# A change to a kernel

A Trainium2 kernel in raw Bass. Each change is traced through the code before it is run; then its result is given, and at the end why.

## The inputs

From the reference program:

~~~python
kernel_name = 'mk_macaron_d1_jaxref_r8_efb70e'
_drawn_inputs = setup_inputs
def setup_inputs(seed: int=0):
    np.random.seed(seed)
    _w = jnp.asarray
    def _L0_attn_setup():
        import jax, jax.numpy as jnp
        import numpy as np
        B, S, D_IN, D_OUT = (4, 256, 128, 128)
        key = jax.random.key(seed)
        k1, k2, k3, k4 = jax.random.split(key, 4)
        scale = 1.0 / np.sqrt(D_IN)
        return {'x': jax.random.normal(k1, (B, S, D_IN), dtype=jnp.float32), 'W_q': jax.random.normal(k2, (D_IN, D_OUT), dtype=jnp.float32) * scale, 'W_k': jax.random.normal(k3, (D_IN, D_OUT), dtype=jnp.float32) * scale, 'W_v': jax.random.normal(k4, (D_IN, D_OUT), dtype=jnp.float32) * scale}
    _L0_attn_in = _L0_attn_setup()
    def _L0_ffn_setup():
        import jax, jax.numpy as jnp
        import numpy as np
        BLOCK = 16
        _GRID = jnp.array([0.0, 0.5, 1.0, 1.5, 2.0, 3.0, 4.0, 6.0], dtype=jnp.float32)
        _MID = jnp.array([0.25, 0.75, 1.25, 1.75, 2.5, 3.5, 5.0], dtype=jnp.float32)
        def fp4_quant_dequant(x):
            shape = x.shape
            xb = x.reshape(shape[:-1] + (shape[-1] // BLOCK, BLOCK))
            scale = jnp.max(jnp.abs(xb), axis=-1, keepdims=True) / 6.0
            scale = jnp.maximum(scale, jnp.float32(1e-12))
            xn = xb / scale
            idx = jnp.searchsorted(_MID, jnp.abs(xn))
            q = _GRID[idx] * jnp.sign(xn) * scale
            return q.reshape(shape)
        def fp4_linear(x, w):
            xq = fp4_quant_dequant(x)
            wq = fp4_quant_dequant(w)
            return jnp.einsum('bsk,nk->bsn', xq, wq)
        key = jax.random.key(seed)
        k1, k2, k3, k4 = jax.random.split(key, 4)
        H, I = (128, 352)
        x = jax.random.normal(k1, (4, 512, H), dtype=jnp.float32)
        w_gate = jax.random.normal(k2, (I, H), dtype=jnp.float32) * 0.02
        w_up = jax.random.normal(k3, (I, H), dtype=jnp.float32) * 0.02
        w_down = jax.random.normal(k4, (H, I), dtype=jnp.float32) * 0.02
        return {'x': x, 'w_gate': w_gate, 'w_up': w_up, 'w_down': w_down}
    _L0_ffn_in = _L0_ffn_setup()
    _d = {'L0_attn_x': _L0_attn_in['x'], 'L0_attn_W_q': _L0_attn_in['W_q'], 'L0_attn_W_k': _L0_attn_in['W_k'], 'L0_attn_W_v': _L0_attn_in['W_v'], 'L0_ffn_w_gate': _L0_ffn_in['w_gate'], 'L0_ffn_w_up': _L0_ffn_in['w_up'], 'L0_ffn_w_down': _L0_ffn_in['w_down']}
    _x0 = _d['L0_attn_x']
    _d['L0_attn_x'] = jax.random.normal(jax.random.fold_in(jax.random.key(seed), 1), (8, 512, 128), dtype=_x0.dtype)
    del _x0
    return _d
def setup_inputs(seed=0):
    import zlib
    import numpy as np
    out = dict(_drawn_inputs(seed))
    spreads = {}
    factors = {'L0_ffn_w_gate': 5.753, 'L0_ffn_w_up': 5.591, 'L0_ffn_w_down': 5.614}
    for name, (base, spread) in spreads.items():
        noise = np.random.default_rng([zlib.crc32(name.encode()), seed]).standard_normal(out[name].shape)
        drawn = base * np.exp(spread * noise) if base else spread * noise
        out[name] = jnp.asarray(drawn.astype(out[name].dtype))
    for name, factor in factors.items():
        out[name] = (out[name] * factor).astype(out[name].dtype)
    return out
~~~

## The kernel

This version passes the check below. Parts that the changes do not touch are left out, as marked.

~~~python
from contextlib import ExitStack
import concourse.bass as bass
from concourse import mybir
F32 = mybir.dt.float32
BF16 = mybir.dt.bfloat16
ALU = mybir.AluOpType
ACT = mybir.ActivationFunctionType
AX = mybir.AxisListType
P = 128
BLOCK = 16
EPS = 1e-5
LEAST_SCALE = 1e-12
ROUND_SQUARE = 0.19 * 2.0 ** 22
ROUND_BASE = 1.125 * 2.0 ** 22
TIE_DOWN = 1.0 + 2.0 ** -21
def macaron_kernel(nc, x, W_q, W_k, W_v, w_gate, w_up, w_down, out):
    B, SEQ, D = x.shape
    F = w_gate.shape[0]
    T = SEQ // P
    NB = D // BLOCK
    FB = F // BLOCK
    FC = -(-F // P)
    FLAST = F - (FC - 1) * P
    WR = 88
# ... lines 25 to 30 stand in the diff
    with ExitStack() as ctx:
        def sb(name, shape, dt=F32):
            return ctx.enter_context(nc.sbuf_tensor(name, shape, dt))
        def bank(name):
            return ctx.enter_context(nc.psum_tensor(name, [P, 512], F32))
        def sem(name):
            return ctx.enter_context(nc.semaphore(name))
        resid = sb("resid", [P, B * T, D])
        ident = sb("ident", [P, P])
# ... lines 40 to 46 left out
        w_raw = [sb("w_gate_raw", [P, WC * D]), sb("w_up_raw", [P, WC * D]), sb("w_down_raw", [P, F])]
        w_amax = sb("w_amax", [P, 3, WC * NB])
        w_nscale = sb("w_nscale", [P, 3, WC * NB])
# ... lines 50 to 56 stand in the diff
        wdT = sb("wdT", [P, FC, D])
        qkv_raw = sb("qkv_raw", [P, 3, P])
        qkT = sb("qkT", [P, 2, P])
        w_qk = sb("w_qk", [P, P])
        w_value = qkv_raw[:, 2, :]
# ... lines 62 to 97 left out
        b_g = ctx.enter_context(nc.psum_tensor("b_g", [P, 2, 512], F32))
        b_u = ctx.enter_context(nc.psum_tensor("b_u", [P, 2, 512], F32))
        b_s = ctx.enter_context(nc.psum_tensor("b_s", [P, 2, 512], F32))
        b_d = bank("b_d")
        s_x0 = sem("x0_loaded")
        s_x1 = sem("x1_loaded")
        s_x2 = sem("x_rest_loaded")
        s_w = [sem("w_gate_loaded"), sem("w_up_loaded"), sem("w_down_loaded")]
# ... lines 106 to 112 stand in the diff
        s_wsq = sem("w_sq_ready")
        s_wq4 = sem("w_q4_ready")
        s_wT = sem("w_transposed")
        s_wcopy = sem("w_copied")
# ... lines 117 to 119 left out
        s_qkc = sem("w_qk_copied")
# ... lines 121 to 123 left out
        s_xinv = sem("x_inv_ready")
# ... lines 125 to 127 left out
        s_xsum = sem("x_sum_done")
# ... lines 129 to 165 left out
        s_hq_dve = sem("last_hq_by_vector")
# ... lines 167 to 172 stand in the diff
                self.mean_var = sb(f"{name}_mean_var", [P, T, 2])
# ... lines 174 to 187 left out
        def steps(step, first, last):
            for k in range(first, last + 1):
                step(k, k)
        def loop(eng, step, first, last, unroll):
            with eng.Fori(first, last + 2 - unroll, unroll) as i:
                for u in range(unroll):
# ... lines 194 to 265 stand in the diff
            attend(B - 1, B - 1, (0,))
# ... lines 267 to 270 left out
            weights("table for feed-forward")
# ... lines 272 to 278 stand in the diff
        def pair(k):
# ... lines 280 to 282 left out
        def rows_to_scale(base, b, k, new_rows):
# ... lines 284 to 287 left out
        def rows_to_normalise(base, b, k, new_rows):
            if base == 0:
                return (b + 2, k % 2) if new_rows and seq(k + 2) else None
            m = AHEAD + k // 2
            return (m, m % 2) if k >= 0 and k % 2 == 0 and m < B else None
# ... lines 293 to 308 stand in the diff
            sp.wait_ge(s_before_last, 1)
            sp.dma_start(out_v[:, (B - 2) * T:(B - 1) * T, :], tiles(B - 2)).then_inc(s_out, 16)
            sp.wait_ge(s_ffn, 2 * B - 2)
            sp.dma_start(out_v[:, (B - 3) * T:(B - 2) * T, :], tiles(B - 3)).then_inc(s_out, 16)
            for part, (t, n) in enumerate(((0, 2), (2, 1), (3, 1))):
                at = (B - 1) * T + t
                sp.wait_ge(s_last, part + 1)
                sp.dma_start(out_v[:, at:at + n, :], resid[:, at:at + n, :]).then_inc(s_out, 16)
            sp.wait_ge(s_out, 16 * (B + 2))
# ... lines 318 to 325 stand in the diff
            g.memset(eps[:, :], EPS).then_inc(s_const, 1)
            g.memset(ident[:, :], 0.0).then_inc(s_const, 1)
            g.memset(ident_b[:, :], 0.0).then_inc(s_const, 1)
            g.memset(causal[:, :], 0.0).then_inc(s_const, 1)
            g.memset(hq[:, :, :, F:], 0.0).then_inc(s_const, 1)
            pool.wait_ge(s_const, 8)
            for m in (ident, ident_b):
                g.affine_select(out=m[:, :], in_=m[:, :], compare_op=ALU.not_equal, fill=1.0, base=0,
                                pattern=[[-1, P]], channel_multiplier=1).then_inc(s_const, 1)
# ... lines 335 to 352 stand in the diff
                    w_quotient(m)
                elif piece == "rescale":
                    w_rescale(m)
# ... lines 356 to 382 left out
            def x_add_magic(n):
                pool.wait_ge(s_xmagic, n + 1)
                pool.wait_ge(s_xgrid, n)
                g.tensor_tensor(x_sum[:, :], x_magic[:, :], x_v4[:, :], ALU.add).then_inc(s_xsum, 1)
# ... lines 387 to 406 left out
            def h_rescale(n, j, start, some=(0, 1)):
# ... lines 408 to 411 left out
                for t in some:
                    g.tensor_tensor(hq[:, j, t, 0:F].rearrange("p (n k) -> p n k", k=BLOCK),
                                    h_ngrid[:, j, t * F:(t + 1) * F].rearrange("p (n k) -> p n k", k=BLOCK),
                                    h_nscale[:, j, t * FB:(t + 1) * FB].unsqueeze(2)
                                    .to_broadcast([P, FB, BLOCK]), ALU.mult).then_inc(s_hq, 1)
            def add_down(b):
                pool.wait_ge(s_dout, b + 1)
# ... lines 419 to 425 stand in the diff
                    if 0 in parts:
                        if not start and k == B + 1:
                            h_rescale(2 * g - 3, 1, False, (0,))
                            add_down(b - 4)
                        elif pair(2 * k - 3):
                            h_rescale(2 * g - 3, 1, start and k == 2)
                        if x1:
                            pool.wait_ge(s_xsum, base + x1[0])
                            x_quotient(base + x1[0], x1[1])
                        if not start and k == B:
                            last_h_quotient(2 * g - 1)
                        elif pair(2 * k - 1):
                            h_quotient(2 * g - 1, 1)
                    if 1 in parts:
                        if x1 and not start:
                            x_add_magic(base + x1[0])
                        if x2:
                            inv_std(ffn_norm, base + x2[0], False)
                        if pair(2 * k - 2):
                            h_rescale(2 * g - 2, 0, start and k == 1)
                    if 2 in parts:
                        if x1:
                            if start:
                                pool.wait_ge(s_xT, x1[0] - 1)
                            x_rescale(base + x1[0], xq[:, x1[1], :, :] if start
                                      else late_xq[:, bass.ds(x1[0] * T, T), :])
                        if pair(2 * k):
                            h_quotient(2 * g, 0)
                        if seq(k - 2) and not start and k < B - 1:
                            add_down(b - 2)
                return step
            def att_step(b, k, parts=range(T)):
# ... lines 458 to 467 left out
                if ahead(k - 3) and 3 in parts:
                    pool.wait_ge(s_xsum, B + b - 3)
                    x_quotient(B + b - 3, (k - 3) % 2)
                if ahead(k - 4) and 3 in parts:
                    x_rescale(B + b - 4, late_xq[:, bass.ds((b - 4) * T, T), :])
            def rows(base):
# ... lines 474 to 485 stand in the diff
                        x_rescale(m, xq[:, m % 2, :, :])
                return part
            run_layers(pool, ffn(0), rows(0), att_step, ffn(B), rows(B), weights)
        @block.scalar
        def _(act):
# ... lines 491 to 510 stand in the diff
                for t in some:
                    last = s.activation(xn[:, par, t, :], resid[:, bass.ds(b * T + t, 1), :], ACT.Identity,
                                        bias=ffn_norm.nmean_rstd[:, t:t + 1], scale=ffn_norm.rstd[:, t:t + 1])
                if some[-1] == T - 1:
                    last.then_inc(ffn_norm.s_rows, 1)
            def x_scales(n):
                act.wait_ge(s_xb, 2 * n + 2)
                act.wait_ge(s_xq, n)
                s.activation(x_nscale[:, :].rearrange("p (a c) -> p a c", c=3), x_down_scale[:, :, 0:3], ACT.Copy,
                             scale=-1.0 / TIE_DOWN).then_inc(s_xscale, 1)
            def h_scales(n, j, start):
                act.wait_ge(s_hmath, 2 * n + 2)
                if not start:
                    act.wait_ge(s_hq, 2 * n - 2)
                s.activation(h_nscale[:, j, :], h_down_scale[:, j, :], ACT.Copy, scale=-1.0 / TIE_DOWN).then_inc(s_hns, 1)
            def x_square(n):
                act.wait_ge(s_xv, n + 1)
                s.activation(x_sq[:, :], x_v4[:, :], ACT.Square, scale=ROUND_SQUARE ** 0.5).then_inc(s_xsq, 1)
            def x_square_in_bank(n):
                act.wait_ge(s_xv, n + 1)
                act.wait_ge(s_xqT, n)
                act.wait_ge(s_xgrid, n)
                s.activation(b_x[:, :], x_v4[:, :], ACT.Square, scale=ROUND_SQUARE ** 0.5).then_inc(s_xmagic, 1)
            def x_round_number(n, squares):
                act.wait_ge(s_xsq, squares)
                act.wait_ge(s_xgrid, n)
                s.activation(x_magic[:, :], x_sq[:, :], ACT.Identity, bias=round_base[:, :]).then_inc(s_xmagic, 1)
            def x_copy(n, par, start):
# ... lines 539 to 541 left out
                s.activation(xqT[:, par, :], b_x[:, :], ACT.Copy).then_inc(s_xqT, 1)
            def silu(n, j, start):
# ... lines 544 to 546 left out
                s.activation(sg[:, j, :, :], b_g[:, :, 0:F], ACT.Silu).then_inc(s_silu, 1)
# ... lines 548 to 554 stand in the diff
                    act.wait_ge(s_hgrid, n)
                s.activation(b_s[:, :, 0:F], h_v4[:, j, :].rearrange("p (t f) -> p t f", t=2), ACT.Square,
                             scale=ROUND_SQUARE ** 0.5).then_inc(s_hsq, 1)
            def last_h_square(n):
                for t in range(2):
                    act.wait_ge(s_hv, n + 1 + t)
                    s.activation(b_u[:, t, 0:F], h_v4[:, 1, t * F:(t + 1) * F], ACT.Square,
                                 scale=ROUND_SQUARE ** 0.5).then_inc(s_hsq, 1)
            def h_copy(n, start):
                for t in range(2):
# ... lines 565 to 567 left out
                    s.activation(hqT[:, t, :], b_g[:, t, 0:FC * P], ACT.Copy).then_inc(s_hqT, 1)
            def ffn_finish(n, b, signal):
                act.wait_ge(s_down, 4 * n + 4)
                s.activation(tiles(b), b_d[:, :].rearrange("p (t d) -> p t d", t=T), ACT.Copy).then_inc(signal, 1)
            def down_copy(n):
                act.wait_ge(s_down, 4 * n + 4)
# ... lines 574 to 580 stand in the diff
                    if 0 in parts:
                        if pair(2 * k - 1):
                            h_scales(2 * g - 1, 1, start and k == 1)
                        if x1:
                            x_scales(base + x1[0])
                        if seq(k):
                            silu(2 * g, 0, start and k == 0)
                        if x1:
                            if start:
                                x_square_in_bank(x1[0])
                            else:
# ... lines 592 to 598 stand in the diff
                            last_h_square(2 * g - 1)
                        elif pair(2 * k - 1):
                            h_square(2 * g - 1, 1, "rounded")
                        if seq(k):
                            silu(2 * g + 1, 1, start and k == 0)
# ... lines 604 to 611 stand in the diff
                            ffn_finish(g - 2, b - 2, s_before_last)
                        elif pair(2 * k - 3) and k < B:
# ... lines 614 to 620 stand in the diff
                            h_square(2 * g, 0, "rounded" if k > 0 else "weights" if start else "scores")
                return step
            def weights(piece, m=0):
                if piece == "table for feed-forward":
                    act.wait_ge(s_table, 1)
                    load_table(ACT.Silu)
                elif piece == "square":
# ... lines 628 to 638 stand in the diff
                act.wait_ge(s_pT, n + 1)
                if not first:
                    act.wait_ge(s_o, n - 1)
                w = (i + 1) * P
                s.activation(probsT[:, i % 2, 0:w], b_u[:, i % 2, 0:w], ACT.Copy).then_inc(s_pTc_act, 1)
            def att_step(b, k, parts=range(T)):
                for i in parts:
# ... lines 646 to 655 left out
                    if seq(k + 1):
                        nxt = (k + 1) % 2
                        if i == 0:
# ... lines 659 to 662 left out
                            s.activation(anT[:, nxt, :], b_x[:, :], ACT.Copy).then_inc(s_anTc, 1)
                        if i == 1:
                            act.wait_ge(s_aq, b + 2)
                            s.activation(aqT[:, nxt, :], b_x[:, :], ACT.Copy).then_inc(s_aqT, 1)
                        if i == 3:
# ... lines 668 to 670 left out
                            s.activation(av[:, nxt, :, :], b_x[:, :].rearrange("p (t d) -> p t d", t=T),
                                         ACT.Copy).then_inc(s_av, 1)
                    if i in (2, 3) and seq(k):
                        probs_copy(n - 1, i - 1, k == 0 and i == 2)
# ... lines 675 to 681 stand in the diff
                    if i == 2 and ahead(k - 2):
                        x_normalise(B + b - 2, b - 2, k % 2, (2, 3))
            def rows(base):
                def part(m, stage):
                    if stage == "transpose":
                        x_copy(base + m, m % 2, base + m < 2)
                    elif base > 0:
                        return
                    elif stage == "normalise":
# ... lines 691 to 700 stand in the diff
        def _(dve):
            v = nc.vector
            v.memset(x_amax[:, T * NB:T * NB + 1], 1.0).then_inc(s_xpad, 1)
            def blocks(ap):
# ... lines 705 to 730 stand in the diff
                    dve.wait_ge(norm.s_rstd, 2 * n)
                for t in range(T):
                    last = v.bn_stats(norm.stats[:, t, :], resid[:, bass.ds(b * T + t, 1), :])
                last.then_inc(norm.s_stats, 1)
            def mean_variance(norm):
                for t in range(T):
                    last = v.bn_aggr(norm.mean_var[:, t, :], norm.stats[:, t, :])
                last.then_inc(norm.s_mean_var, 1)
# ... lines 739 to 742 left out
            def x_down(n):
                dve.wait_ge(s_xb, 2 * n + 1)
                dve.wait_ge(s_xscale, n)
                v.tensor_scalar(x_down_scale[:, :, 0:3], x_amax[:, :].rearrange("p (a c) -> p a c", c=3),
                                TIE_DOWN / 6.0, LEAST_SCALE, ALU.mult, ALU.max).then_inc(s_xb, 1)
# ... lines 748 to 773 left out
            def x_take_magic(n):
                dve.wait_ge(s_xsum, n + 1)
                dve.wait_ge(s_xq, n)
                v.tensor_tensor(x_ngrid[:, :], x_magic[:, :], x_sum[:, :], ALU.subtract).then_inc(s_xgrid, 1)
            def x_add_square(n):
                dve.wait_ge(s_xmagic, n + 1)
                dve.wait_ge(s_xgrid, n)
                v.scalar_tensor_tensor(x_sum[:, :], b_x[:, :], ROUND_BASE, x_v4[:, :],
                                       ALU.add, ALU.add).then_inc(s_xsum, 1)
            def x_take_square(n):
                dve.wait_ge(s_xsum, n + 1)
                dve.wait_ge(s_xq, n)
                v.scalar_tensor_tensor(x_ngrid[:, :], b_x[:, :], ROUND_BASE, x_sum[:, :],
                                       ALU.add, ALU.subtract).then_inc(s_xgrid, 1)
# ... lines 788 to 814 left out
            def finish_last():
                for done, bank, t, n in ((8 * B - 2, b_d[:, 0:2 * P], 0, 2), (8 * B - 1, b_x[:, 0:P], 2, 1),
                                         (8 * B, b_s[:, 0, 0:P], 3, 1)):
                    at = (B - 1) * T + t
                    dve.wait_ge(s_down, done)
# ... lines 820 to 826 stand in the diff
                    if 0 in parts:
                        if pair(2 * k - 1):
                            hidden(2 * g - 1, 1)
                        if x1:
# ... lines 831 to 855 left out
                    if 2 in parts:
# ... lines 857 to 874 left out
                        if seq(k) and (start or k < B - 1):
# ... lines 876 to 883 stand in the diff
                dve.wait_ge(s_pT, n + 1)
                if not first:
                    dve.wait_ge(s_o, n - 1)
                w = (i + 1) * P
                v.tensor_copy(probsT[:, i % 2, 0:w], b_u[:, i % 2, 0:w]).then_inc(s_pTc_dve, 1)
            def add_mixed(b, par):
# ... lines 890 to 895 left out
                last.then_inc(s_att, 1)
# ... lines 897 to 941 left out
            def rows(base):
                def part(m, stage):
# ... lines 944 to 950 left out
                    elif stage == "scales":
# ... lines 952 to 954 left out
# ... lines 955 to 961 stand in the diff
        def _(pe):
            t_ = nc.tensor
            pe.wait_ge(s_const, 11)
            def w_transpose(m):
# ... lines 966 to 983 stand in the diff
                elif piece == "qk product":
                    pe.wait_ge(s_qkTc, 1)
                    t_.matmul(b_d[:, 0:P], qkT[:, 0, :], qkT[:, 1, :], start=True, stop=True).then_inc(s_qk, 1)
# ... lines 987 to 990 left out
            def x_transpose(n, rows, start):
# ... lines 992 to 994 left out
                for t in range(T):
                    last = t_.transpose(b_x[:, t * P:(t + 1) * P], rows(t), ident[:, :])
                last.then_inc(s_xT, 1)
            def gate(n, j, g, par, bank):
# ... lines 999 to 1005 stand in the diff
                    if bank == "copied":
                        pe.wait_ge(s_hqT, 2 * n - 7 + t)
                    elif bank == "attention":
                        pe.wait_ge(s_att, B - 1 + t)
                    c = 2 * j + t
# ... lines 1011 to 1025 stand in the diff
                    if last_pair and t == 1:
# ... lines 1027 to 1031 left out
                    for c in range(FC):
                        last = t_.transpose(b_g[:, t, c * P:(c + 1) * P], hq[:, j, t, c * P:(c + 1) * P], ident[:, :])
                    last.then_inc(s_hT, 1)
            def down(n, j, g, b, k, start):
# ... lines 1036 to 1042 stand in the diff
                        pe.wait_ge(s_before_last, 1)
                    elif j == 0 and t == 0:
# ... lines 1045 to 1053 left out
                    for c in range(FC):
                        r = P if c < FC - 1 else FLAST
                        last = t_.matmul(at, hqT[0:r, t, c * P:(c + 1) * P], wdT[0:r, c, :],
                                         start=not start and not before_last and c == 0,
# ... lines 1058 to 1064 stand in the diff
                    if 0 in parts:
                        if seq(k):
                            gate(2 * g, 0, g, k % 2, first_bank if k == 0 else "silu" if k == 1 else "copied")
                    if 1 in parts:
                        if seq(k):
                            up(2 * g, 0, k % 2, start and k == 0)
                        if pair(2 * k - 3):
                            h_transpose(2 * g - 3, 1, False, seq(k), not start and k == B + 1)
                        if seq(k):
                            gate(2 * g + 1, 1, g, k % 2, "silu" if k < 2 else "copied")
                        if not start and k == B - 1:
                            up(2 * g + 1, 1, k % 2, False)
                        if pair(2 * k - 3):
                            down(2 * g - 3, 1, g - 2, b - 2, k - 2, start)
                        if seq(k) and (start or k < B - 1):
# ... lines 1080 to 1086 stand in the diff
                            down(2 * g - 2, 0, g - 1, b - 1, k - 1, start)
                return step
            def scores(n, i, par, b, first):
# ... lines 1090 to 1119 left out
            def att_step(b, k, parts=range(T)):
                nxt = (k + 1) % 2
                for i in parts:
# ... lines 1123 to 1142 left out
                    if seq(k + 1):
                        if i == 0:
# ... lines 1145 to 1147 left out
                            for t in range(T):
                                last = t_.transpose(b_x[:, t * P:(t + 1) * P], an[:, t, :], ident[:, :])
                            last.then_inc(s_anT, 1)
                        if i == 1:
                            pe.wait_ge(s_anTc, b + 2)
                            t_.matmul(b_x[:, :], w_qk[:, :], anT[:, nxt, :], start=True, stop=True).then_inc(s_aq, 1)
                        if i == 2:
                            pe.wait_ge(s_aqT, b + 2)
                            for t in range(T):
                                last = t_.matmul(b_x[:, t * P:(t + 1) * P], anT[:, nxt, t * P:(t + 1) * P], w_value,
                                                 start=True, stop=True)
                            last.then_inc(s_avp, 1)
# ... lines 1160 to 1166 stand in the diff
                last_ffn(b, k, new_rows, parts)
            def rows(base):
                def part(m, stage):
                    if stage == "transpose":
# ... lines 1171 to 1192 left out
~~~

## The check

Each version is built for the chip and then run in the instruction-level simulator with its race detector on. The run must end, and the outputs must be finite and agree with the reference within bounds. A version can fail by a data race, a semaphore race, a deadlock, NaN or inf, wrong values, a read of memory that it has not written, or a refusal by the build. The simulator fills memory that was never written with NaN and refuses most reads of bytes that still belong to an earlier tile. The race detector takes semaphore waits and drains, with what follows from them, as order. Queue order serves between TensorE's matmuls and transposes, except in the row-tile case below; on another engine it does not order a compute instruction's write after an earlier compute instruction's read, whatever the distance. It also counts as data races, when nothing orders them, two engines on one PSUM bank and 32-partition quadrant, reads included; two matmuls from different row tiles of one tiling mode into one bank and quadrant; and two Pool instructions in which different Q7 cores both read or both write the same 16 partitions, the cores being counted from each operand's start partition. A wait on an engine's compute instruction covers its earlier compute instructions. Most reads of SBUF or PSUM bytes last written under another tensor's name are refused, padding included.

## Change 1, to the kernel above

~~~diff
--- before.py
+++ after.py
@@ -25,6 +25,7 @@
     WC = F // WR
     PAIRS = 2
     AHEAD = 5
+    AWAKE = 10
     assert D == P and T == 4 and WR * WC == F and T * NB + 1 == 33 and 2 * FB == 44
     x_v = x.rearrange("b (t p) d -> p (b t) d", p=P)
     out_v = out.rearrange("b (t p) d -> p (b t) d", p=P)
@@ -50,7 +51,6 @@
         w_down_scale = sb("w_down_scale", [P, 3, WC * NB])
         w_inv = sb("w_inv", [P, 3, WC * NB])
         w_v4 = sb("w_v4", [P, 3, 512])
-        w_sq = sb("w_sq", [P, 3, 512], BF16)
         w_sum = sb("w_sum", [P, 3, 512])
         w_q4 = sb("w_q4", [P, 3, 512])
         wguT = sb("wguT", [P, 2, F])
@@ -106,7 +106,6 @@
         s_wqkv = sem("wqkv_loaded")
         s_const = sem("constants_made")
         s_table = sem("tables_loaded")
-        s_wzero = sem("w_raw_zeroed")
         s_wmath = sem("w_math")
         s_wround = sem("w_round_math")
         s_wv = sem("w_v4_ready")
@@ -167,6 +166,10 @@
         s_before_last = sem("sequence_before_last_finished")
         s_last = sem("last_sequence_parts_finished")
         s_out = sem("stored")
+        def w_sq(m):
+            return b_u[:, m, :] if m < 2 else b_d
+        def w_rows(m):
+            return WR if m < 2 else P
         class LayerNorm:
             def __init__(self, name):
                 self.stats = sb(f"{name}_stats", [P, T, 6])
@@ -194,72 +197,72 @@
                     step(i + u, first + u)
         def run_layers(eng, first, first_rows, attend, last, last_rows, weights):
             first_rows(0, "statistics")
-            weights("quantise", 0)
+            weights("largest", 0)
+            weights("inverse", 0)
             first_rows(0, "normalise")
             weights("quotient", 0)
-            first_rows(1, "statistics")
+            weights("largest", 1)
             first_rows(0, "scales")
             weights("square", 0)
-            weights("quantise", 1)
+            weights("inverse", 1)
             weights("round", 0)
+            weights("qk turn")
+            weights("keep awake")
             weights("quotient", 1)
-            first_rows(0, "rounding")
+            first_rows(0, "square")
             weights("rescale", 0)
             weights("square", 1)
             first_rows(0, "grid")
+            weights("qk copy")
             weights("turn", 0)
-            first_rows(1, "normalise")
             weights("copy", 0)
             weights("round", 1)
+            weights("qk product")
             first_rows(0, "transpose")
-            weights("quantise", 2)
             weights("rescale", 1)
-            weights("quotient", 2)
+            weights("qk product copy")
+            first_rows(1, "statistics")
             weights("turn", 1)
             weights("copy", 1)
-            first_rows(1, "scales")
+            first(0, 0, False, (0,))
+            weights("largest", 2)
+            weights("inverse", 2)
+            first_rows(1, "normalise")
+            weights("quotient", 2)
             first_rows(2, "statistics")
             weights("square", 2)
+            first(0, 0, False, (1,))
+            first_rows(2, "normalise")
+            first_rows(1, "scales")
+            first(0, 0, False, (2,))
+            first_rows(1, "square")
+            first_rows(1, "grid")
             weights("round", 2)
-            first_rows(1, "rounding")
-            first_rows(2, "normalise")
-            first_rows(1, "grid")
-            first(0, 0, False, (0,))
             weights("rescale", 2)
-            first_rows(2, "scales")
-            first(0, 0, False, (1,))
+            first(0, 0, False, (3,))
             weights("turn", 2)
             weights("copy", 2)
-            first(0, 0, False, (2,))
-            first_rows(3, "statistics")
-            weights("qk")
-            first_rows(2, "rounding")
-            weights("qk product")
-            first(1, 1, False, (0,))
-            first_rows(3, "normalise")
-            first(1, 1, False, (1,))
-            first_rows(2, "grid")
-            first(1, 1, False, (2,))
+            first(1, 1)
             loop(eng, first, 2, B - 3, 2)
             first(B - 2, B - 2, True, (0,))
             attend(-2, -2, (0, 1, 2))
-            first(B - 2, B - 2, True, (1, 2))
+            first(B - 2, B - 2, True, (1, 2, 3))
             attend(-2, -2, (3,))
             attend(-1, -1, (0,))
             first(B - 1, B - 1, True, (0,))
             attend(-1, -1, (1,))
             first(B - 1, B - 1, True, (1,))
             attend(-1, -1, (2,))
-            first(B - 1, B - 1, True, (2,))
+            first(B - 1, B - 1, True, (2, 3))
             first(B, B, True, (0, 1))
             attend(-1, -1, (3,))
-            first(B, B, True, (2,))
+            first(B, B, True, (2, 3))
             first(B + 1, B + 1, True, (0,))
             attend(0, 0, (0,))
             first(B + 1, B + 1, True, (1,))
             attend(0, 0, (1, 2, 3))
             attend(1, 1, (0, 1, 2))
-            first(B + 1, B + 1, True, (2,))
+            first(B + 1, B + 1, True, (2, 3))
             attend(1, 1, (3,))
             steps(attend, 2, B - 3)
             attend(B - 2, B - 2, (0, 1, 2, 3))
@@ -272,7 +275,7 @@
             attend(B, B, (0, 1, 2))
             last(0, 0, False, (0,))
             attend(B, B, (3,))
-            last(0, 0, False, (1, 2))
+            last(0, 0, False, (1, 2, 3))
             steps(last, 1, B + 1)
         def seq(k):
             return 0 <= k < B
@@ -293,16 +296,10 @@
         @block.sync
         def _(sp):
             sp.dma_start(resid[:, 0:T, :], x_v[:, 0:T, :]).then_inc(s_x0, 16)
-            sp.wait_ge(s_wzero, 2)
-            sp.dma_start(w_raw[0][0:WR, :].rearrange("p (c k) -> p c k", c=WC),
-                         w_gate.rearrange("(c p) k -> p c k", p=WR)).then_inc(s_w[0], 16)
             sp.dma_start(w_raw[1][0:WR, :].rearrange("p (c k) -> p c k", c=WC),
                          w_up.rearrange("(c p) k -> p c k", p=WR)).then_inc(s_w[1], 16)
             sp.dma_start(resid[:, T:2 * T, :], x_v[:, T:2 * T, :]).then_inc(s_x1, 16)
-            sp.dma_start(w_raw[2][:, :], w_down).then_inc(s_w[2], 16)
             sp.dma_start(resid[:, 2 * T:, :], x_v[:, 2 * T:, :]).then_inc(s_x2, 16)
-            for n, w in enumerate((W_q, W_k, W_v)):
-                sp.dma_start(qkv_raw[:, n, :], w).then_inc(s_wqkv, 16)
             with sp.Fori(0, B - 3) as b:
                 sp.wait_ge(s_ffn, b + B + 1)
                 sp.dma_start(out_v[:, bass.ds(b * T, T), :], tiles(b)).then_inc(s_out, 16)
@@ -318,8 +315,6 @@
         @block.gpsimd
         def _(pool):
             g = nc.gpsimd
-            g.memset(w_raw[0][:, :], 0.0).then_inc(s_wzero, 1)
-            g.memset(w_raw[1][:, :], 0.0).then_inc(s_wzero, 1)
             g.memset(minus_half[:, :], -0.5).then_inc(s_const, 1)
             g.memset(round_base[:, :], ROUND_BASE).then_inc(s_const, 1)
             g.memset(minus_one[:, :], -1.0).then_inc(s_const, 1)
@@ -335,18 +330,18 @@
             g.affine_select(out=causal[:, :], in_=causal[:, :], compare_op=ALU.is_ge, fill=-3.0e38, base=0,
                             pattern=[[-1, P]], channel_multiplier=1).then_inc(s_const, 1)
             def w_quotient(m):
-                n = F if m == 2 else WC * D
+                n, r = F if m == 2 else WC * D, w_rows(m)
                 pool.wait_ge(s_wmath, 3 * m + 3)
-                g.tensor_tensor(w_v4[:, m, 0:n].rearrange("p (n k) -> p n k", k=BLOCK),
-                                w_raw[m][:, 0:n].rearrange("p (n k) -> p n k", k=BLOCK),
-                                w_inv[:, m, 0:n // BLOCK].unsqueeze(2).to_broadcast([P, n // BLOCK, BLOCK]),
+                g.tensor_tensor(w_v4[0:r, m, 0:n].rearrange("p (n k) -> p n k", k=BLOCK),
+                                w_raw[m][0:r, 0:n].rearrange("p (n k) -> p n k", k=BLOCK),
+                                w_inv[0:r, m, 0:n // BLOCK].unsqueeze(2).to_broadcast([r, n // BLOCK, BLOCK]),
                                 ALU.mult).then_inc(s_wv, 1)
             def w_rescale(m):
-                n = F if m == 2 else WC * D
+                n, r = F if m == 2 else WC * D, w_rows(m)
                 pool.wait_ge(s_wround, 2 * m + 2)
-                g.tensor_tensor(w_q4[:, m, 0:n].rearrange("p (n k) -> p n k", k=BLOCK),
-                                w_v4[:, m, 0:n].rearrange("p (n k) -> p n k", k=BLOCK),
-                                w_nscale[:, m, 0:n // BLOCK].unsqueeze(2).to_broadcast([P, n // BLOCK, BLOCK]),
+                g.tensor_tensor(w_q4[0:r, m, 0:n].rearrange("p (n k) -> p n k", k=BLOCK),
+                                w_v4[0:r, m, 0:n].rearrange("p (n k) -> p n k", k=BLOCK),
+                                w_nscale[0:r, m, 0:n // BLOCK].unsqueeze(2).to_broadcast([r, n // BLOCK, BLOCK]),
                                 ALU.mult).then_inc(s_wq4, 1)
             def weights(piece, m=0):
                 if piece == "quotient":
@@ -419,7 +414,7 @@
                 g = nc.gpsimd
                 g.tensor_tensor(tiles(b), tiles(b), down_out[:, :, :], ALU.add).then_inc(s_ffn, 1)
             def ffn(base):
-                def step(b, k, new_rows=True, parts=(0, 1, 2)):
+                def step(b, k, new_rows=True, parts=(0, 1, 2, 3)):
                     g = base + b
                     start = base == 0
                     x1, x2 = rows_to_scale(base, b, k, new_rows), rows_to_normalise(base, b, k, new_rows)
@@ -474,12 +469,11 @@
                 def part(m, stage):
                     if base > 0:
                         return
-                    if stage == "statistics":
+                    if stage == "normalise":
                         inv_std(ffn_norm, m, m == 0)
                     elif stage == "scales":
+                        pool.wait_ge(s_xsum, m)
                         x_quotient(m, m % 2)
-                    elif stage == "rounding":
-                        x_add_magic(m)
                     elif stage == "grid":
                         if m >= 2:
                             pool.wait_ge(s_xT, m - 1)
@@ -491,20 +485,29 @@
             s = nc.scalar
             def load_table(function):
                 s.activation(function_of_constant[:, :], minus_half[:, :], function).then_inc(s_table, 1)
+            s.dma_start(w_raw[0][0:WR, :].rearrange("p (c k) -> p c k", c=WC),
+                        w_gate.rearrange("(c p) k -> p c k", p=WR)).then_inc(s_w[0], 16)
+            for n, w in enumerate((W_q, W_k)):
+                s.dma_start(qkv_raw[:, n, :], w).then_inc(s_wqkv, 16)
             act.wait_ge(s_const, 1)
             load_table(ACT.Silu)
+            s.dma_start(w_raw[2][:, :], w_down).then_inc(s_w[2], 16)
+            s.dma_start(qkv_raw[:, 2, :], W_v).then_inc(s_wqkv, 16)
             def w_square(m):
                 act.wait_ge(s_wv, m + 1)
-                n = F if m == 2 else WC * D
-                s.activation(w_sq[:, m, 0:n], w_v4[:, m, 0:n], ACT.Square, scale=ROUND_SQUARE ** 0.5).then_inc(s_wsq, 1)
+                if m == 2:
+                    act.wait_ge(s_qkc, 1)
+                n, r = F if m == 2 else WC * D, w_rows(m)
+                s.activation(w_sq(m)[0:r, 0:n], w_v4[0:r, m, 0:n], ACT.Square,
+                             scale=ROUND_SQUARE ** 0.5).then_inc(s_wsq, 1)
             def w_copy(m):
                 act.wait_ge(s_wT, m + 1)
                 if m < 2:
-                    s.activation(wguT[:, m, :], b_g[:, m, 0:F], ACT.Copy).then_inc(s_wcopy, 1)
+                    s.activation(wguT[:, m, :], b_s[:, m, 0:F], ACT.Copy).then_inc(s_wcopy, 1)
                 else:
-                    s.activation(wdT[:, 0:FC - 1, :], b_s[:, 0, 0:(FC - 1) * P].rearrange("p (c n) -> p c n", n=P),
+                    s.activation(wdT[:, 0:FC - 1, :], b_d[:, 0:(FC - 1) * P].rearrange("p (c n) -> p c n", n=P),
                                  ACT.Copy, scale=0.5).then_inc(s_wcopy, 1)
-                    s.activation(wdT[0:FLAST, FC - 1, :], b_s[0:FLAST, 0, (FC - 1) * P:FC * P],
+                    s.activation(wdT[0:FLAST, FC - 1, :], b_d[0:FLAST, (FC - 1) * P:FC * P],
                                  ACT.Copy, scale=0.5).then_inc(s_wcopy, 1)
             def x_normalise(n, b, par, some=range(T)):
                 act.wait_ge(ffn_norm.s_rstd, 2 * n + 2)
@@ -548,7 +551,7 @@
             def h_square(n, j, bank):
                 act.wait_ge(s_hv, n + 1)
                 if bank == "weights":
-                    act.wait_ge(s_wcopy, 4)
+                    act.wait_ge(s_wcopy, 2)
                 elif bank == "scores":
                     act.wait_ge(s_exp, 4 * B)
                 else:
@@ -574,7 +577,7 @@
                 act.wait_ge(s_ffn, n)
                 s.activation(down_out[:, :, :], b_d[:, :].rearrange("p (t d) -> p t d", t=T), ACT.Copy).then_inc(s_dout, 1)
             def ffn(base):
-                def step(b, k, new_rows=True, parts=(0, 1, 2)):
+                def step(b, k, new_rows=True, parts=(0, 1, 2, 3)):
                     g = base + b
                     start = base == 0
                     x1, x2 = rows_to_scale(base, b, k, new_rows), rows_to_normalise(base, b, k, new_rows)
@@ -592,7 +595,7 @@
                                 x_square(base + x1[0])
                     if 1 in parts:
                         if x1 and not start:
-                            x_round_number(base + x1[0], 4 + x1[0])
+                            x_round_number(base + x1[0], x1[0] + 1)
                         if pair(2 * k - 3):
                             h_copy(2 * g - 3, False)
                         if not start and k == B:
@@ -604,8 +607,8 @@
                         if x2:
                             act.wait_ge(s_xv, base + x2[0] - 1)
                             x_normalise(base + x2[0], x2[0], x2[1])
-                        if seq(k):
-                            h_scales(2 * g, 0, start and k == 0)
+                        if seq(k) and not (start and k == 0):
+                            h_scales(2 * g, 0, False)
                         if pair(2 * k - 3) and start:
                             ffn_finish(g - 2, b - 2, s_ffn)
                         elif k == B:
@@ -614,7 +617,9 @@
                             down_copy(g - 2)
                         if pair(2 * k - 2):
                             h_copy(2 * g - 2, start and k == 1)
-                    if 2 in parts:
+                    if 2 in parts and start and k == 0:
+                        h_scales(2 * g, 0, True)
+                    if 3 in parts:
                         if seq(k + 1) and (start or k > 0):
                             x_copy(g + 1, (k + 1) % 2, start and k < 1)
                         if seq(k):
@@ -628,11 +633,11 @@
                     w_square(m)
                 elif piece == "copy":
                     w_copy(m)
-                elif piece == "qk":
+                elif piece == "qk copy":
                     act.wait_ge(s_qkT, 1)
                     s.activation(qkT[:, :, :], b_d[:, 0:2 * P].rearrange("p (m n) -> p m n", n=P),
                                  ACT.Copy).then_inc(s_qkTc, 1)
-                elif piece == "qk product":
+                elif piece == "qk product copy":
                     act.wait_ge(s_qk, 1)
                     s.activation(w_qk[:, :], b_d[:, 0:P], ACT.Copy, scale=float(D) ** -0.5).then_inc(s_qkc, 1)
             def probs_copy(n, i, first):
@@ -675,7 +680,7 @@
                     if i == 0 and ahead(k - 4):
                         x_scales(B + b - 4)
                         x_square(B + b - 4)
-                        x_round_number(B + b - 4, 3 + b - 3)
+                        x_round_number(B + b - 4, b - 3)
                     if i == 1 and ahead(k - 2):
                         act.wait_ge(s_xv, B + b - 3)
                         x_normalise(B + b - 2, b - 2, k % 2, (0, 1))
@@ -691,10 +696,9 @@
                         if m >= 2:
                             act.wait_ge(s_xv, m - 1)
                         x_normalise(m, m, m % 2)
-                    elif stage == "rounding":
+                    elif stage == "square":
                         x_scales(m)
-                        x_square(m)
-                        x_round_number(m, m + 1)
+                        x_square_in_bank(m)
                 return part
             run_layers(act, ffn(0), rows(0), att_step, ffn(B), rows(B), weights)
         @block.vector
@@ -705,26 +709,28 @@
                 return ap.rearrange("p (n k) -> p n k", k=BLOCK)
             def halves(buffer, j):
                 return buffer[:, j, :].rearrange("p (t f) -> p t f", t=2)
-            def w_quantise(m):
-                n = F if m == 2 else WC * D
+            def w_largest(m):
+                n, r = F if m == 2 else WC * D, w_rows(m)
                 c = n // BLOCK
                 dve.wait_ge(s_w[m], 16)
-                v.tensor_reduce(w_amax[:, m, 0:c], blocks(w_raw[m][:, 0:n]), AX.X, ALU.max,
+                v.tensor_reduce(w_amax[0:r, m, 0:c], blocks(w_raw[m][0:r, 0:n]), AX.X, ALU.max,
                                 apply_absolute_value=True).then_inc(s_wmath, 1)
                 dve.wait_ge(s_wmath, 3 * m + 1)
-                v.tensor_scalar(w_down_scale[:, m, 0:c], w_amax[:, m, 0:c], TIE_DOWN / 6.0, LEAST_SCALE,
+                v.tensor_scalar(w_down_scale[0:r, m, 0:c], w_amax[0:r, m, 0:c], TIE_DOWN / 6.0, LEAST_SCALE,
                                 ALU.mult, ALU.max)
-                v.tensor_scalar(w_nscale[:, m, 0:c], w_amax[:, m, 0:c], -1.0 / 6.0, -LEAST_SCALE,
+                v.tensor_scalar(w_nscale[0:r, m, 0:c], w_amax[0:r, m, 0:c], -1.0 / 6.0, -LEAST_SCALE,
                                 ALU.mult, ALU.min).then_inc(s_wmath, 1)
+            def w_inverse(m):
+                c, r = (F if m == 2 else WC * D) // BLOCK, w_rows(m)
                 dve.wait_ge(s_wmath, 3 * m + 2)
-                v.reciprocal(w_inv[:, m, 0:c], w_down_scale[:, m, 0:c]).then_inc(s_wmath, 1)
+                v.reciprocal(w_inv[0:r, m, 0:c], w_down_scale[0:r, m, 0:c]).then_inc(s_wmath, 1)
             def w_round(m):
-                n = F if m == 2 else WC * D
+                n, r = F if m == 2 else WC * D, w_rows(m)
                 dve.wait_ge(s_wsq, m + 1)
-                v.scalar_tensor_tensor(w_sum[:, m, 0:n], w_sq[:, m, 0:n], ROUND_BASE, w_v4[:, m, 0:n],
+                v.scalar_tensor_tensor(w_sum[0:r, m, 0:n], w_sq(m)[0:r, 0:n], ROUND_BASE, w_v4[0:r, m, 0:n],
                                        ALU.add, ALU.add).then_inc(s_wround, 1)
                 dve.wait_ge(s_wround, 2 * m + 1)
-                v.scalar_tensor_tensor(w_v4[:, m, 0:n], w_sq[:, m, 0:n], ROUND_BASE, w_sum[:, m, 0:n],
+                v.scalar_tensor_tensor(w_v4[0:r, m, 0:n], w_sq(m)[0:r, 0:n], ROUND_BASE, w_sum[0:r, m, 0:n],
                                        ALU.add, ALU.subtract).then_inc(s_wround, 1)
             def moments(norm, n, b, start):
                 if not start:
@@ -820,7 +826,7 @@
                     v.tensor_tensor(resid[:, at:at + n, :], bank.rearrange("p (t d) -> p t d", t=n),
                                     resid[:, at:at + n, :], ALU.add).then_inc(s_last, 1)
             def ffn(base):
-                def step(b, k, new_rows=True, parts=(0, 1, 2)):
+                def step(b, k, new_rows=True, parts=(0, 1, 2, 3)):
                     g = base + b
                     start = base == 0
                     x1, x2 = rows_to_scale(base, b, k, new_rows), rows_to_normalise(base, b, k, new_rows)
@@ -876,8 +882,10 @@
                             h_inverse(2 * g, 0, start and k == 0)
                 return step
             def weights(piece, m=0):
-                if piece == "quantise":
-                    w_quantise(m)
+                if piece == "largest":
+                    w_largest(m)
+                elif piece == "inverse":
+                    w_inverse(m)
                 elif piece == "round":
                     w_round(m)
             def probs_copy(n, i, first):
@@ -955,7 +963,9 @@
                         x_down(m)
                         x_inverse(m)
                     elif stage == "grid":
-                        x_take_magic(m)
+                        x_add_square(m)
+                        dve.wait_ge(s_xsum, m + 1)
+                        x_take_square(m)
                 return part
             run_layers(dve, ffn(0), rows(0), att_step, ffn(B), rows(B), weights)
         @block.tensor
@@ -966,18 +976,22 @@
                 pe.wait_ge(s_wq4, m + 1)
                 if m < 2:
                     for c in range(WC):
-                        last = t_.transpose(b_g[:, m, c * WR:(c + 1) * WR], w_q4[0:WR, m, c * D:(c + 1) * D],
+                        last = t_.transpose(b_s[:, m, c * WR:(c + 1) * WR], w_q4[0:WR, m, c * D:(c + 1) * D],
                                             ident[0:WR, 0:WR])
                 else:
                     for c in range(FC):
                         r = P if c < FC - 1 else FLAST
-                        last = t_.transpose(b_s[0:r, 0, c * P:(c + 1) * P], w_q4[:, m, c * P:c * P + r], ident[:, :])
+                        last = t_.transpose(b_d[0:r, c * P:(c + 1) * P], w_q4[:, m, c * P:c * P + r], ident[:, :])
                 last.then_inc(s_wT, 1)
             def weights(piece, m=0):
                 if piece == "turn":
                     w_transpose(m)
-                elif piece == "qk":
-                    pe.wait_ge(s_wqkv, 48)
+                elif piece == "keep awake":
+                    pe.wait_ge(s_xinv, 1)
+                    for _ in range(AWAKE):
+                        t_.matmul(b_g[:, 1, 0:P], ident[:, :], ident[:, :], start=True, stop=True)
+                elif piece == "qk turn":
+                    pe.wait_ge(s_wqkv, 32)
                     for m in range(2):
                         last = t_.transpose(b_d[:, m * P:(m + 1) * P], qkv_raw[:, m, :], ident[:, :])
                     last.then_inc(s_qkT, 1)
@@ -999,7 +1013,7 @@
                 if j == 0:
                     pe.wait_ge(s_xqT, g + 1)
                 if bank == "weights":
-                    pe.wait_ge(s_wcopy, 2)
+                    pe.wait_ge(s_wcopy, 1)
                 elif bank == "silu":
                     pe.wait_ge(s_silu, n)
                 for t in range(2):
@@ -1011,15 +1025,15 @@
                     last = t_.matmul(b_g[:, t, 0:F], xqT[:, par, c * P:(c + 1) * P], wguT[:, 0, :], start=True, stop=True)
                 last.then_inc(s_gate, 1)
             def up(n, j, par, start):
-                if not start:
+                if start:
+                    pe.wait_ge(s_wcopy, 2)
+                else:
                     pe.wait_ge(s_h, n)
                 for t in range(2):
                     c = 2 * j + t
                     last = t_.matmul(b_u[:, t, 0:F], xqT[:, par, c * P:(c + 1) * P], wguT[:, 1, :], start=True, stop=True)
                 last.then_inc(s_up, 1)
             def h_transpose(n, j, start, after_gate, last_pair=False):
-                if start:
-                    pe.wait_ge(s_wcopy, 4)
                 if after_gate:
                     pe.wait_ge(s_silu, n + 4)
                 for t in range(2):
@@ -1036,7 +1050,7 @@
                 before_last = not start and k == B - 2
                 for t in range(2):
                     if j == 0 and t == 0 and isinstance(g, int) and g == 0:
-                        pe.wait_ge(s_qkc, 1)
+                        pe.wait_ge(s_wcopy, 4)
                     elif j == 0 and t == 0 and (start or k == 0):
                         pe.wait_ge(s_ffn, g)
                     elif j == 0 and t == 0 and k == B - 1:
@@ -1058,7 +1072,7 @@
                                          stop=(c == FC - 1))
                     last.then_inc(s_down, 1)
             def ffn(base):
-                def step(b, k, new_rows=True, parts=(0, 1, 2)):
+                def step(b, k, new_rows=True, parts=(0, 1, 2, 3)):
                     g = base + b
                     start = base == 0
                     first_bank = "weights" if start else "attention"
@@ -1080,7 +1094,7 @@
                             up(2 * g + 1, 1, k % 2, False)
                         if pair(2 * k - 2):
                             h_transpose(2 * g - 2, 0, start and k == 1, seq(k))
-                    if 2 in parts:
+                    if 3 in parts:
                         if seq(k + 1) and (start or k > 0):
                             x_transpose(g + 1, early_rows((k + 1) % 2) if start else late_rows(b + 1), False)
                         if pair(2 * k - 2):
@@ -1160,7 +1174,7 @@
                         if i == 3 and k >= 0:
                             scores(n + 1, 0, nxt, b + 1, False)
             last_ffn = ffn(B)
-            def ffn_after_attention(b, k, new_rows=True, parts=(0, 1, 2)):
+            def ffn_after_attention(b, k, new_rows=True, parts=(0, 1, 2, 3)):
                 if k == 0 and 1 in parts:
                     pe.wait_ge(s_pTc_act, 2 * B)
                     pe.wait_ge(s_pTc_dve, 2 * B)
~~~

### Trace

1. The hunks in order.
- `AWAKE = 10` is a new constant.
- The SBUF tensor `w_sq` (BF16) and the semaphore `s_wzero` go.
- `w_sq(m)` becomes a function returning `b_u[:, m, :]` or `b_d`; `w_rows` gives 88 or 128 rows.
- `run_layers` is reordered, the quantise piece is split, and steps get a part 3.
- Sync loses the DMAs of `w_gate`, `w_down` and the three qkv weights.
- Pool loses the zeroing memsets and uses `0:r`; its row stages change.
- Scalar issues `w_gate`, `W_q`, `W_k`, then `w_down` and `W_v`. Squares go to PSUM, and weight copies read `b_s` and `b_d`.
- Waits on `s_wcopy` and the counts of `x_round_number` change.
- Vector splits quantise and takes the square of x from `b_x`.
- TensorE transposes weights into `b_s`/`b_d`, adds matmuls into `b_g[:, 1, 0:P]`, lowers `s_wqkv` from 48 to 32, and moves `s_wcopy` waits.

2. Rows 88 to 127 of `w_raw[0]` and `w_raw[1]` now hold NaN. Does anything read them? `w_largest`, `w_inverse`, `w_quotient`, `w_square`, `w_round` and `w_rescale` all slice `0:r` with r = 88, and the transpose takes `w_q4[0:WR, ...]`. Every read stays within written rows.

3. Squares in `b_u`: Scalar writes bank m, and Vector reads it twice in `w_round` after `s_wsq` reaches m+1. Square 1 may overlap round 0, but those are banks 1 and 0. The next user is `up(0)`, which waits `s_wcopy >= 2`. That needs `s_wT` 2, `s_wq4` 2 and `s_wround` 4, so both banks have been read. Each `scalar_tensor_tensor` has one PSUM input and one SBUF input, so the PSUM page's limit of one PSUM tensor input is kept.

4. `b_s`: turns 0 and 1 write banks 0 and 1, and the copies read them. `h_square(0)` with "weights" waits `s_wcopy >= 2`, after both reads. For `wguT`, `gate(0)` waits 1 and reads half 0; `up(0)` waits 2 and reads half 1. Ordered.

5. `b_d` carries four uses.
- The qk turn writes it, and "qk copy" reads it after `s_qkT`.
- The product writes after `s_qkTc`, and its copy reads after `s_qk` and raises `s_qkc`.
- `w_square(2)` waits `s_qkc >= 1`, and Vector reads the square. Turn 2 waits `s_wq4 >= 3`, hence `s_wround` 6.
- The copy of turn 2 raises `s_wcopy` to 1+1+2 = 4, and the first `down` waits 4. That also covers `wdT`, so the wait removed from `h_transpose` has a replacement at the reader.

6. Row counts: `x_square_in_bank` raises `s_xmagic` directly, so only later rows raise `s_xsq`. In part 1 of a step the wait is `x1[0] + 1` = m + 1; in attention, row B + b - 4 is m = b - 4 and waits b - 3 = m + 1. These agree. The prologue now scales rows 0 and 1 and normalises up to 2, and `first(1, 1)` runs with new rows on; `rows_to_normalise` gives row 3 there. The body of `rows_to_scale` is left out.

7. `b_x` between square and transpose: the square of row 1 waits `s_xqT >= 1` and `s_xgrid >= 1`, so the copy of row 0 and Vector's reads have ended. Pool's quotient m waits `s_xsum >= m`, which follows the previous sum's read of `x_v4`. The waits inside `x_transpose` are left out.

8. Keep awake: ten matmuls write `b_g[:, 1, 0:P]`, each `start=True`, read by nobody. The later gate is on the same engine, where queue order serves. The wait `s_xinv >= 1` comes from Vector's row-0 "scales", which follows only pieces fed by DMA, Scalar and Pool. No cycle appears there.

9. The qkv loads. Three DMAs each add 16 to one semaphore: the loop over `(W_q, W_k)` with `.then_inc(s_wqkv, 16)`, and `s.dma_start(qkv_raw[:, 2, :], W_v).then_inc(s_wqkv, 16)`. The total is 48, and the wait is now `pe.wait_ge(s_wqkv, 32)`. Can the third increment arrive before that wait passes? Between the groups Scalar only does `act.wait_ge(s_const, 1)`, a table load and the `w_down` DMA. None of these waits for `W_q`, `W_k` or TensorE, so all three may be in flight at once.

10. Could sharing the Scalar queue order them? The Trainium skill's DMA page says that completion is not FIFO per issuing engine, and that DMAs in flight on one semaphore can fill each other's count. So 32 can be met by W_q + W_k, W_q + W_v, or mixed parts. The transpose of `qkv_raw[:, 1, :]` could then run before `W_k` landed. In the former code the only wait was for 48, the whole sum, which only all three increments can meet.

11. Who now waits for `W_v`? `w_value = qkv_raw[:, 2, :]` is read in the attention matmul after `pe.wait_ge(s_aqT, b + 2)`. The printed code has no wait for 48, and nothing in that chain depends on `W_v`. Some attention lines are left out, but the former wait for 48 sat on this same engine. On the printed lines this read is unordered with the DMA write, a data race, though met far later than the wait of step 9.

12. Other loads: `w_gate`, `w_up`, `w_down` and the x parts each have their own semaphore, waited at 16. Those are unambiguous.

13. Weighing: the PSUM reuse and weight-row slicing close. The fault met first is `pe.wait_ge(s_wqkv, 32)` against three unordered increments of 16, present on every schedule and reached early. The unguarded `W_v` read comes second, as a data race. The forecast is a semaphore race, with a data race as the nearest alternative.

Verdict before the run: it fails with a semaphore race (chance of passing: 6 in 100).

### Result

The version failed with a semaphore race.

~~~text
SemaphoreRace: PE (I-3103) waits for semaphore $106 wqkv_loaded >= 32, which can be met by Activation (I-735) (incremented it to 16), Activation (I-736) (incremented it to 32) and also by Activation (I-736) (incremented it to 32), Activation (I-740) (incremented it to 48): on hardware the wait may pass after either.
~~~

## Trying a fix

Steps 9 and 10 found this: I-735, I-736 and I-740 are the `W_q`, `W_k` and `W_v` DMAs on `wqkv_loaded`, so 32 is ambiguous. `W_v` needs its own semaphore, and step 11's unguarded `w_value` read needs a TensorE wait on it.

~~~diff
--- before.py
+++ after.py
@@ -105,4 +105,5 @@
         s_w = [sem("w_gate_loaded"), sem("w_up_loaded"), sem("w_down_loaded")]
         s_wqkv = sem("wqkv_loaded")
+        s_wvalue = sem("w_value_loaded")
         s_const = sem("constants_made")
         s_table = sem("tables_loaded")
@@ -493,5 +494,5 @@
             load_table(ACT.Silu)
             s.dma_start(w_raw[2][:, :], w_down).then_inc(s_w[2], 16)
-            s.dma_start(qkv_raw[:, 2, :], W_v).then_inc(s_wqkv, 16)
+            s.dma_start(qkv_raw[:, 2, :], W_v).then_inc(s_wvalue, 16)
             def w_square(m):
                 act.wait_ge(s_wv, m + 1)
@@ -998,4 +999,5 @@
                 elif piece == "qk product":
                     pe.wait_ge(s_qkTc, 1)
+                    pe.wait_ge(s_wvalue, 16)
                     t_.matmul(b_d[:, 0:P], qkT[:, 0, :], qkT[:, 1, :], start=True, stop=True).then_inc(s_qk, 1)
             def early_rows(par):
~~~

`s_wqkv` now totals 32, so its wait needs both DMAs in full. `s_wvalue` is waited at its full 16 in "qk product", ahead of every attention matmul on TensorE. The `W_v` DMA needs only `s_const` and a table load, so no cycle forms. The new semaphore takes the place of `s_wzero`. The main risk is a second fault in the reordered `b_x` or row stages, whose waits are partly left out. Chance of passing: 84 in 100.

The patched version passed the check.

The pass confirms that splitting the semaphore removes the reported race; the patched version was not run on a chip. It cures the fault and also gives the `w_value` reads a wait on TensorE. That wait stands early, in "qk product", so the product and what follows it on TensorE no longer overlap the `W_v` load. The later place is `if i == 2:` in `att_step`. No run tested the added wait alone.

## Why change 1 failed

The rule is in the message and on the Trainium skill's DMA page: completion is not FIFO per issuing engine, and DMAs sharing one semaphore can fill each other's count. A wait on such a semaphore is sound when every increment that it does not count is ordered after the wait, or after the increments that it counts. The earlier wait for 48 left no increment uncounted, and it stood ahead of the transposes of `W_q` and `W_k` and of the attention matmuls alike. With the wait at 32, a chip could transpose `W_q` or `W_k` before it has landed; no chip run measured how often.

The trace in hindsight. The forecast was right. Steps 9 and 10 decided it. Step 10 spells out the case of `W_k` missing; the message's second pair leaves out the first load, `W_q`, which falls only under step 10's "mixed parts", but the cause is the same. The waits at 16 that step 12 gives for the x parts are on left-out lines. Step 11 rested partly on left-out attention lines; the patched version adds a wait for `W_v` ahead of that read, though no run reported that race. Steps 6 and 7 left bodies unseen; the patched version leaves those lines as they were and passes, which settles them for the check only.

To carry over. When a wait on a semaphore shared by several DMAs is lowered below the sum of all their increments, check whether each DMA that it no longer counts is ordered after that wait or after the completion of the DMAs that it counts, and which wait still covers the uncounted DMA's own reader.
